# A change to a kernel

A Trainium2 kernel in raw Bass. Each change is traced through the code before it is run; then its result is given, and at the end why.

## The inputs

From the reference program:

~~~python
kernel_name = 'mk_gnn_preln_d1_gnn_r8_49c34e'
_drawn_inputs = setup_inputs
def setup_inputs(seed: int=0):
    np.random.seed(seed)
    _w = jnp.asarray
    def _rec_inputs():
        import jax
        import jax.numpy as jnp
        _gk = jax.random.key(seed)
        x = -0.000202 + 1 * jax.random.normal(jax.random.fold_in(_gk, 1), (12500, 128), jnp.float32)
        _s = jax.random.randint(jax.random.fold_in(_gk, 2), (200000,), 0, 12500, jnp.int32)
        _d = jax.random.randint(jax.random.fold_in(_gk, 3), (200000,), 0, 12500, jnp.int32)
        _loop = jnp.arange(12500, dtype=jnp.int32)
        src = jnp.concatenate([_s, _d, _loop])
        dst = jnp.concatenate([_d, _s, _loop])
        _o = jnp.argsort(dst, stable=True)
        src = src[_o]
        dst = dst[_o]
        edge_attr_64 = 0.000155561 + 1.00019 * jax.random.normal(jax.random.fold_in(_gk, 11), (412500, 64), jnp.float32)
        return (x, src, dst, edge_attr_64)
    x, src, dst, edge_attr_64 = _rec_inputs()
    def _L0_gnn_setup():
        import jax, jax.numpy as jnp
        import numpy as np
        N_NODES, N_EDGES = (6250, 75000)
        NODE_DIM, EDGE_DIM = (128, 64)
        H, HD = (4, 32)
        key = jax.random.key(seed)
        k = jax.random.split(key, 6)
        node_features = jax.random.normal(k[0], (N_NODES, NODE_DIM), jnp.float32)
        edge_indices = jax.random.randint(k[1], (2, N_EDGES), 0, N_NODES, jnp.int32)
        edge_features = jax.random.normal(k[2], (N_EDGES, EDGE_DIM), jnp.float32)
        W_node = jax.random.normal(k[3], (H * HD, NODE_DIM), jnp.float32) / np.sqrt(NODE_DIM).astype(np.float32)
        W_edge = jax.random.normal(k[4], (H * HD, EDGE_DIM), jnp.float32) / np.sqrt(EDGE_DIM).astype(np.float32)
        a = jax.random.normal(k[5], (H, 3 * HD), jnp.float32)
        return {'node_features': node_features, 'edge_indices': edge_indices, 'edge_features': edge_features, 'W_node': W_node, 'W_edge': W_edge, 'a': a}
    _L0_gnn_all = _L0_gnn_setup()
    _L0_gnn_in = {k: v for k, v in _L0_gnn_all.items() if k in ('W_node', 'W_edge', 'a')}
    del _L0_gnn_all
    return {'x': x, 'src': src, 'dst': dst, 'edge_attr_64': edge_attr_64, 'L0_gnn_W_node': _L0_gnn_in['W_node'], 'L0_gnn_W_edge': _L0_gnn_in['W_edge'], 'L0_gnn_a': _L0_gnn_in['a']}
def setup_inputs(seed=0):
    import zlib
    import numpy as np
    out = dict(_drawn_inputs(seed))
    spreads = {}
    factors = {}
    for name, (base, spread) in spreads.items():
        noise = np.random.default_rng([zlib.crc32(name.encode()), seed]).standard_normal(out[name].shape)
        drawn = base * np.exp(spread * noise) if base else spread * noise
        out[name] = jnp.asarray(drawn.astype(out[name].dtype))
    for name, factor in factors.items():
        out[name] = (out[name] * factor).astype(out[name].dtype)
    return out
~~~

## The kernel

This version passes the check below. Parts that the changes do not touch are left out, as marked.

~~~python
import concourse.bass as bass
from concourse import mybir
from contextlib import ExitStack
P = 128
N = 12500
E = 412500
D = 128
H = 4
HD = 32
K = 64
W = 98
NP = P * W
T = 3224
KB = 13
BLOCKS = T // KB
PAIRS2 = BLOCKS // 2
SLOTS = 4
HB = HD + 1
VAL = H * HB
ROW = VAL + H
COL = KB + 1
CL = 512
CE = P * T // CL
SENTINEL = 16000
BIG = 2.0 ** 126
EPS = 1e-5
NG = 7
STEPS = W // NG
UN = 8
ITERS = BLOCKS // UN
RING = 8
PIECES = 8
PT = T // PIECES
def graph_attention_kernel(nc, x, x_t, src, dstf, dst16, lasts, ends, first, ea, w_node, w_node_t, a_blk, we2,
                           ident_c, centre_c, cols_c, out):
    fp32, bf16, i32, i16 = mybir.dt.float32, mybir.dt.bfloat16, mybir.dt.int32, mybir.dt.int16
    ALU = mybir.AluOpType
    ACT = mybir.ActivationFunctionType
    ds = bass.ds
    rows = nc.dram_tensor("rows_scratch", [NP, ROW], fp32).ap()
    tnode_d = nc.dram_tensor("tnode_scratch", [NP, H], fp32).ap()
    rest_d = nc.dram_tensor("rest_scratch", [NP, 1], fp32).ap()
    tdst_d = nc.dram_tensor("tdst_scratch", [P * T + NP, H], fp32).ap()
    state_d = nc.dram_tensor("state_scratch", [P * T + 1, ROW], fp32).ap()
    ctx = ExitStack()
    with ctx:
        def sb(name, shape, dt):
            return ctx.enter_context(nc.sbuf_tensor(name, shape, dt))
        def ps(name, cols):
            return ctx.enter_context(nc.psum_tensor(name, [P, cols], fp32))
        def sem(name):
            return ctx.enter_context(nc.semaphore(name))
        big = sb("big", [P, T * H], fp32)
        td = big[:, :].rearrange("p (t h) -> p t h", h=H)
        hT = big[:, 0:NP]
        xr = big[:, 0:NP].rearrange("p (w d) -> p w d", d=D)
        idx = sb("idx", [P, 2, SLOTS * KB], i32)
        slots = sb("slots", [P, SLOTS * KB, ROW], fp32)
        V = sb("V", [P, 2, ROW * COL], fp32)
        R = sb("R", [P, 2, KB, ROW], fp32)
        eab = sb("eab", [P, 2, KB * P], fp32)
        pen = sb("pen", [P, BLOCKS, H, COL], bf16)
        pen_a = sb("pen_a", [P, T], bf16)
        att = sb("att", [P, H * COL], fp32)
        z = sb("z", [P, H * KB], fp32)
        z2 = sb("z2", [P, H * KB], fp32)
        dm = sb("dm", [P, H * KB], fp32)
# ... lines 68 to 76 left out
        cols = sb("cols", [P, W + 4], fp32)
        last_b = sb("last_b", [P, CL], fp32)
        half_n = sb("half_n", [P, W + 1], fp32)
        sgn = sb("sgn", [P, W + 1], fp32)
        chunk_i = sb("chunk_i", [P, W + 1], i32)
        within = sb("within", [P, W + 1], fp32)
        cnt = sb("cnt", [P, W + 1], fp32)
        deg = sb("deg", [P, W], fp32)
        none_f = sb("none_f", [P, W], fp32)
        pick = sb("pick", [P, W], fp32)
        put_i = sb("put_i", [P, W], i32)
        get_i = sb("get_i", [P, W], i32)
        rest = sb("rest", [P, W], fp32)
        tnode = sb("tnode", [P, W, H], fp32)
# ... lines 91 to 96 left out
        ends_s = sb("ends_s", [P, 4], fp32)
        first_i = sb("first_i", [P, 1], i32)
        t_first = sb("t_first", [P, H], fp32)
        x_first = sb("x_first", [P, D], fp32)
        rest_first = sb("rest_first", [P, 1], fp32)
        s_first = sb("s_first", [P, ROW], fp32)
        flag = sb("flag", [P, 8], fp32)
        fe_i = sb("fe_i", [P, 1], i32)
        fix_i = sb("fix_i", [P, 1], i32)
        assert UN % (2 * SLOTS) == 0 and BLOCKS % UN == 0 and T % PIECES == 0
        slot_flat = slots[:, :, :].rearrange("p a b -> p (a b)")
        sq = [slot_flat[:, k * NG * P:(k + 1) * NG * P] for k in range(2)]
        row_t = [slot_flat[:, 2 * NG * P + k * NG * ROW:2 * NG * P + (k + 1) * NG * ROW].rearrange("p (w r) -> p w r", r=ROW)
# ... lines 110 to 114 left out
        junk = pen[:, :, :, :].rearrange("p a b c -> p (a b c)")
        junk_a = [junk[:, k * CL:(k + 1) * CL] for k in range(9)]
        junk_v = [junk[:, 9 * CL + k * CE:9 * CL + (k + 1) * CE] for k in range(RING)]
        junk_w = V[:, 1, :].bitcast(bf16)[:, 0:T]
        A = ps("A", 2048)
# ... lines 120 to 126 left out
        WE = D + 2 * H
        proj = [(0, 3, ps_ae[0]), (3, 6, ps_ae[1]), (6, 7, ps_w)]
        loaded_x = [sem(f"loaded_x{k}") for k in range(STEPS)]
        loaded_w, loaded_ends, loaded_dst, loaded_lasts = (
            sem("loaded_w"), sem("loaded_ends"), sem("loaded_dst"), sem("loaded_lasts"))
        filled, tdst_filled, zeroed, zero_stored = sem("filled"), sem("tdst_filled"), sem("zeroed"), sem("zero_stored")
        half_done, w_done, w_copied, consts = sem("half_done"), sem("w_done"), sem("w_copied"), sem("consts")
        centre_done, squared, var_done, var_copied, std_done, projected, rows_ready = (
            sem("centre_done"), sem("squared"), sem("var_done"), sem("var_copied"), sem("std_done"),
            sem("projected"), sem("rows_ready"))
        rows_stored = [sem(f"rows_stored{k}") for k in range(2)]
        chunk_ready, chunk_dma, chunk_used = sem("chunk_ready"), [sem(f"chunk_dma{k}") for k in range(RING)], sem("chunk_used")
        put_ready, tnode_stored, scattered, rest_ready, rest_stored = (
            sem("put_ready"), sem("tnode_stored"), sem("scattered"), sem("rest_ready"), sem("rest_stored"))
        pen_a_done, pen_set, pen_done, first_dma, flags_done = (
            sem("pen_a_done"), sem("pen_set"), sem("pen_done"), sem("first_dma"), sem("flags_done"))
        td_dma = [sem(f"td_dma{k}") for k in range(PIECES)]
        idx_dma = [sem(f"idx_dma{k}") for k in range(2)]
        ea_dma = [sem(f"ea_dma{k}") for k in range(2)]
        gather_dma = [sem(f"gather_dma{k}") for k in range(SLOTS)]
        store_dma = [sem(f"store_dma{k}") for k in range(2)]
        ae_done, logits_done, d_ready, w_ready, a_ready, val_done, scanned, copied = (
            sem("ae_done"), sem("logits_done"), sem("d_ready"), sem("w_ready"), sem("a_ready"), sem("val_done"),
            sem("scanned"), sem("copied"))
        end_packed, end_t, mf_done, fac_done, sf_done, end_back, fix_gather, fix_max, fix_exp, fix_ready, fix_dma = (
            sem("end_packed"), sem("end_t"), sem("mf_done"), sem("fac_done"), sem("sf_done"), sem("end_back"),
            sem("fix_gather"), sem("fix_max"), sem("fix_exp"), sem("fix_ready"), sem("fix_dma"))
        get_dma = [sem(f"get_dma{k}") for k in range(STEPS)]
        slots_taken = sem("slots_taken")
        em_done, group_done, stored = sem("em_done"), sem("group_done"), sem("stored")
        x_again = [sem(f"x_again{k}") for k in range(STEPS // 2)]
        block = ctx.enter_context(nc.Block())
        def after(eng, s, v):
            if not (isinstance(v, int) and v <= 0):
                eng.wait_ge(s, v)
        def loop(eng, body):
            for q in range(UN):
                body(0, q)
            with eng.Fori(1, ITERS) as it:
                for q in range(UN):
                    body(it, q)
        EB = ITERS * UN
        hk = lambda a: a.rearrange("p (h t) -> p h t", h=H)
        vcols = lambda k: V[:, k, :].rearrange("p (c t) -> p c t", t=COL)
        mcols = lambda k: V[:, k, VAL * COL:ROW * COL]
        def tail_views():
            f = {}
            o = 0
            def take(n, parts=P):
                nonlocal o
                a = v_tail[0:parts, o:o + n]
                o += n
                return a
            f["pk"], f["pm"] = take(VAL), take(VAL)
            f["pw"], f["mk"] = take(P), take(P)
# ... lines 182 to 186 left out
            def more(n, parts=P):
                nonlocal q
                a = r0[0:parts, q:q + n]
                q += n
                return a
            f["mf4"], f["g1"], f["g2"], f["sf4"] = more(P + 1, H), more(P, H), more(P, H), more(P + 1, H)
            f["cf"] = more(ROW)
# ... lines 194 to 198 left out
            assert q <= KB * ROW
            return f
        @block.sync
        def _(sp):
            sp.dma_start(last_b[:, :], lasts.broadcast_to([P, CL])).then_inc(loaded_lasts, 16)
            sp.dma_start(cols[:, :], cols_c).then_inc(loaded_lasts, 16)
            for a, b in ((w_raw, w_node), (we_raw, we2), (a_sb, a_blk), (centre, centre_c), (ident, ident_c)):
                sp.dma_start(a[:, :], b).then_inc(loaded_w, 16)
            sp.dma_start(w_ext[:, 0:D], w_node_t).then_inc(loaded_w, 16)
            for g in range(STEPS):
                sp.dma_start(hT[:, g * NG * P:(g + 1) * NG * P], x_t[:, g * NG * P:(g + 1) * NG * P]).then_inc(loaded_x[g], 16)
            sp.dma_start(dst_s, dstf).then_inc(loaded_dst, 16)
            sp.dma_start(ends_s[:, :], ends).then_inc(loaded_ends, 16)
            sp.dma_start(first_i[:, :], first).then_inc(loaded_ends, 16)
            sp.wait_ge(zeroed, 1)
            sp.dma_start(state_d[P * T:P * T + 1, :], zero_row[:, :]).then_inc(zero_stored, 16)
            td_rows = tdst_d[0:P * T, :].rearrange("(p t) h -> p (t h)", p=P)
            sp.dma_start(idx[:, 0, :], src[:, 0:SLOTS * KB]).then_inc(idx_dma[0], 16)
            sp.wait_ge(filled, 1)
            for k in range(H):
                sp.wait_ge(centre_done, 8 + k)
                sp.dma_start(td_rows[:, k * T:(k + 1) * T], fill).then_inc(tdst_filled, 16)
            for g in range(STEPS):
                sp.wait_ge(rows_ready, g + 1)
                sp.dma_start(rows.rearrange("(p w) r -> p w r", p=P)[:, g * NG:(g + 1) * NG, :], row_t[g % 2]).then_inc(rows_stored[g % 2], 16)
                if g == 6:
                    sp.wait_ge(tdst_filled, 64)
                    for d in range(2):
                        sp.dma_start(eab[:, d, :], ea[d * P:(d + 1) * P, :]).then_inc(ea_dma[d], 16)
            sp.dma_start(tnode_d.rearrange("(p w) h -> p (w h)", p=P), tnode[:, :, :].rearrange("p w h -> p (w h)")).then_inc(tnode_stored, 16)
            sp.wait_ge(rest_ready, 1)
            sp.dma_start(rest_d.rearrange("(p w) a -> p (w a)", p=P), rest[:, :]).then_inc(rest_stored, 16)
            sp.wait_ge(scattered, 16 * W)
            for k in range(PIECES):
                a, b = k * PT * H, (k + 1) * PT * H
                sp.dma_start(big[:, a:b], td_rows[:, a:b]).then_inc(td_dma[k], 16)
            state_rows = state_d[0:P * T, :].rearrange("(p t) r -> p (t r)", p=P)
            def store(b, k):
                sp.wait_ge(copied, b + 1)
                sp.dma_start(state_rows[:, ds(b * (KB * ROW), KB * ROW)], R[:, k, :, :].rearrange("p t r -> p (t r)")).then_inc(store_dma[k], 16)
            def body(it, q):
                i = it * UN + q
                if q % SLOTS == 0:
                    j = it * 2 + q // SLOTS
                    after(sp, gather_dma[SLOTS - 1], j * (16 * KB))
                    sp.dma_start(idx[:, 1 - q // SLOTS, :], src[:, ds(j * (SLOTS * KB) + SLOTS * KB, SLOTS * KB)]).then_inc(idx_dma[1 - q // SLOTS], 16)
                if q % 2 == 0:
                    d = it * (UN // 2) + q // 2
                    sp.wait_ge(ae_done, d + 1)
                    sp.dma_start(eab[:, q // 2 % 2, :], ea[ds(d * P + 2 * P, P), :]).then_inc(ea_dma[q // 2 % 2], 16)
                if not (isinstance(i, int) and i == 0):
                    store(i - 1, 1 - q % 2)
            loop(sp, body)
            store(EB - 1, 1)
            sp.wait_ge(d_ready, EB)
            for m in range(STEPS // 2):
                a, b = m * 2 * NG, (m + 1) * 2 * NG
                sp.dma_start(xr[:, a:b, :], x.rearrange("(p w) d -> p w d", p=P)[:, a:b, :]).then_inc(x_again[m], 16)
            o = out[0:NP, :].rearrange("(p w) d -> p w d", p=P)
            for g in range(STEPS):
                sp.wait_ge(group_done, g + 1)
                sp.dma_start(o[:, g * NG:(g + 1) * NG, :], xr[:, g * NG:(g + 1) * NG, :]).then_inc(stored, 16)
            sp.wait_ge(stored, 16 * STEPS)
            sp.wait_ge(fix_dma, 16)
        @block.gpsimd
        def _(pool):
            def gather(buf, table, index, done):
                pool.indirect_dma_start(buf, None, table, bass.IndirectOffsetOnAxis(ap=index, axis=0)).then_inc(done, 16)
            def scatter(table, index, buf, done):
                pool.indirect_dma_start(table, bass.IndirectOffsetOnAxis(ap=index, axis=0), buf, None).then_inc(done, 16)
            nc.gpsimd.memset(minus_half[:, :], -0.5)
            pool.drain()
            pool.wait_ge(loaded_lasts, 32)
            nc.gpsimd.tensor_tensor(half_n[:, :], cols[:, 0:W + 1], minus_half[:, 0:1].broadcast_to([P, W + 1]), ALU.add).then_inc(half_done, 1)
            for k in range(W + 1):
                if k % 9 == 0:
                    pool.wait_ge(chunk_ready, k // 9 + 1)
                if k >= RING:
                    pool.wait_ge(chunk_used, k - RING + 1)
                gather(ring[:, k % RING, :], dst16[:, :], chunk_i[:, k:k + 1], chunk_dma[k % RING])
            pool.wait_ge(tdst_filled, 64)
            pool.wait_ge(put_ready, 1)
            for g in range(STEPS):
                pool.wait_ge(rows_ready, g + 1)
                for n in range(NG):
# ... lines 284 to 287 left out
            gather(t_first[:, :], tnode_d[:, :], first_i[:, 0:1], first_dma)
            for k in range(2):
                pool.wait_ge(rows_stored[k], 16 * (STEPS // 2))
            def body(it, q):
                s = q % SLOTS
                if s == 0:
                    pool.wait_ge(idx_dma[q // SLOTS], it * 16 + 16)
                after(pool, val_done, it * UN + q - SLOTS + 1)
                pool.sem_inc(slots_taken, 1)
                for j in range(KB):
                    gather(slots[:, s * KB + j, :], rows[:, :], idx[:, q // SLOTS, s * KB + j:s * KB + j + 1], gather_dma[s])
            loop(pool, body)
            pool.wait_ge(rest_stored, 16)
            gather(x_first[:, :], x[:, :], first_i[:, 0:1], first_dma)
            gather(rest_first[:, :], rest_d[:, :], first_i[:, 0:1], first_dma)
            pool.wait_ge(flags_done, 1)
            pool.wait_ge(zero_stored, 16)
            for k in range(2):
                pool.wait_ge(store_dma[k], 16 * (BLOCKS // 2))
            pool.wait_ge(val_done, BLOCKS)
            gather(s_first[:, :], state_d[:, :], fe_i[:, 0:1], fix_gather)
            for g in range(STEPS):
                if g >= 7:
                    pool.wait_ge(group_done, g - 6)
                for n in range(NG):
                    k = g * NG + n
                    gather(slots[:, k % 49, :], state_d[:, :], get_i[:, k:k + 1], get_dma[g])
            pool.wait_ge(fix_ready, 1)
            pool.wait_ge(stored, 16 * STEPS)
            scatter(out[:, :], fix_i[:, 0:1], x_first[:, :], fix_dma)
        @block.scalar
        def _(act):
            act.wait_ge(half_done, 1)
            act.wait_ge(loaded_lasts, 32)
            def count_chunks(m):
                for k in range(9 * m, 9 * m + 9):
                    nc.scalar.activation(junk_a[k % 9], last_b[:, :], ACT.Sign, bias=half_n[:, k:k + 1], scale=-1.0, accum_out=sgn[:, k:k + 1])
                act.drain()
                nc.scalar.activation(chunk_i[:, 9 * m:9 * m + 9], sgn[:, 9 * m:9 * m + 9], ACT.Copy, bias=CL / 2.0, scale=0.5).then_inc(chunk_ready, 1)
            def copy_weights():
                act.wait_ge(w_done, 1)
                act.wait_ge(consts, 1)
                nc.scalar.copy(w_ext[:, D:D + 2 * H], ps_x[:, 128:128 + 2 * H])
                nc.scalar.copy(w_att[0:K, 0:H], ps_x[0:K, 256:256 + H])
                nc.scalar.copy(w_att[K:2 * K, H:2 * H], ps_x[K:2 * K, 256:256 + H]).then_inc(w_copied, 1)
            def node_step(g):
                act.wait_ge(centre_done, g + 1)
                after(act, var_done, g - 1)
                nc.scalar.activation(sq[g % 2], centred[g % 2], ACT.Square)
                nc.scalar.activation(hT[:, g * NG * P:(g + 1) * NG * P], centred[g % 2], ACT.Relu).then_inc(squared, 1)
            def deviation(part):
                a, b = part * W // 2, (part + 1) * W // 2
                act.wait_ge(var_copied, part + 1)
                nc.scalar.activation(std[:, a:b], var_s[:, a:b], ACT.Sqrt).then_inc(std_done, 1)
            count_chunks(0)
            copy_weights()
            for g in range(STEPS):
                node_step(g)
                if g < 10:
                    count_chunks(g + 1)
            deviation(0)
            deviation(1)
            act.wait_ge(pen_a_done, 1)
            act.wait_ge(pen_set, 1)
            for h in range(H):
                last = nc.scalar.activation(pen[:, :, h, 1:COL], pen_a[:, :].rearrange("p (b t) -> p b t", t=KB), ACT.Relu)
            last.then_inc(pen_done, 1)
            def body(it, q):
                i = it * UN + q
                v = q % 2
                act.wait_ge(d_ready, i + 1)
                after(act, val_done, i - 1)
                nc.scalar.activation(w_exp[v], D1[:, v, :], ACT.Exp).then_inc(w_ready, 1)
                after(act, scanned, i)
                nc.scalar.activation(a_all.rearrange("p (h v t) -> p h v t", h=H, v=HB),
                                     D2[:, v, :].rearrange("p (h a t) -> p h a t", h=H, a=1).broadcast_to([P, H, HB, COL]),
                                     ACT.Exp).then_inc(a_ready, 1)
                if not (isinstance(i, int) and i == 0):
                    copy_state(i - 1, 1 - v, it, q)
            def copy_state(b, k, it, q):
                if isinstance(b, int):
                    after(act, store_dma[k], 16 * (b // 2))
                else:
                    after(act, store_dma[k], it * (8 * UN) + 16 * ((q - 1) // 2))
                nc.scalar.copy(R[:, k, :, :], vcols(k)[:, :, 1:COL].rearrange("p c t -> p t c")).then_inc(copied, 1)
            loop(act, body)
            act.wait_ge(scanned, EB)
            copy_state(EB - 1, 1, 0, 0)
            act.wait_ge(mf_done, 1)
            f = tail_views()
            nc.scalar.activation(f["e1"], f["e1"], ACT.Exp)
            nc.scalar.activation(f["e2"], f["e2"], ACT.Exp)
            nc.scalar.activation(f["g1"], f["g1"], ACT.Exp)
            nc.scalar.activation(f["g2"], f["g2"], ACT.Exp).then_inc(fac_done, 1)
            act.wait_ge(fix_max, 1)
            nc.scalar.activation(f["fx"], f["fx"], ACT.Exp).then_inc(fix_exp, 1)
            for g in range(STEPS):
                act.wait_ge(get_dma[g], 16 * NG)
                after(act, group_done, g - 1)
                k = g * NG % 49
                nc.scalar.activation(f["em"][g % 2], slots[:, k:k + NG, VAL:ROW], ACT.Exp, scale=-1.0).then_inc(em_done, 1)
        @block.vector
        def _(dve):
# ... lines 391 to 398 left out
            dve.drain().then_inc(filled, 1)
            dve.sem_inc(zeroed, 1)
            dve.sem_inc(consts, 1)
            def count_within(k):
                dve.wait_ge(chunk_dma[k % RING], 16 * (k // RING + 1))
                nc.vector.tensor_scalar(junk_v[k % RING], ring[:, k % RING, :], cols[:, k:k + 1], None, ALU.is_lt, ALU.add,
                                        accum_out=within[:, k:k + 1]).then_inc(chunk_used, 1)
            def variance(part):
                a, b = part * W // 2, (part + 1) * W // 2
                dve.wait_ge(var_done, 7 * (part + 1))
                nc.vector.tensor_scalar(var_s[:, a:b], var_p[part], 1.0 / D, EPS, ALU.mult, ALU.add).then_inc(var_copied, 1)
            def project_copy(g):
                dve.wait_ge(projected, g + 1)
                after(dve, rows_stored[g % 2], 16 * (g // 2))
                for a, b, bank in proj:
                    v = bank[:, 0:(b - a) * WE].rearrange("p (w r) -> p w r", r=WE)
# ... lines 415 to 468 left out
            dve.drain()
            for g in range(STEPS):
                project_copy(g)
            nc.vector.memset(pen[:, :, :, 0:1], -BIG).then_inc(pen_set, 1)
# ... lines 473 to 490 left out
            def targets(k):
                dve.wait_ge(td_dma[k], 16)
                a, b = k * PT, (k + 1) * PT
                if k == 0:
                    dve.wait_ge(first_dma, 16)
                    nc.vector.tensor_copy(td[:, 0, :], t_first[:, :])
                    dve.drain()
                for h in range(H):
                    nc.vector.tensor_tensor_scan(td[:, a:b, h], pen_a[:, a:b], td[:, a:b, h],
                                                 td[:, a - 1, h:h + 1] if k else -BIG, ALU.min, ALU.max)
            def logits(it, q):
                i = it * UN + q
                v = q % 2
                s = q % SLOTS
                dve.wait_ge(gather_dma[s], it * (32 * KB) + 16 * KB * (q // SLOTS + 1))
                nc.vector.tensor_tensor(hk(z[:, :]), slots[:, s * KB:(s + 1) * KB, VAL:ROW].rearrange("p t h -> p h t"),
                                        td[:, ds(i * KB, KB), :].rearrange("p t h -> p h t"), ALU.add)
                dve.drain()
                if v == 0:
                    dve.wait_ge(ae_done, it * (UN // 2) + q // 2 + 1)
                nc.vector.tensor_tensor(hk(z2[:, :]), hk(z[:, :]),
                                        ps_ae[q // 2 % 2][:, v * H * KB:(v + 1) * H * KB].rearrange("p (t h) -> p h t", h=H),
                                        ALU.add).then_inc(logits_done, 1)
                dve.drain()
                nc.vector.scalar_tensor_tensor(hk(att[:, :])[:, :, 1:COL], hk(z2[:, :]), 0.2, hk(z2[:, :]), ALU.mult, ALU.max)
                dve.drain()
                after(dve, copied, i - 1)
                nc.vector.tensor_tensor_scan(mcols(v), pen[:, ds(i, 1), :, :].rearrange("p a h t -> p (a h t)"), att[:, :], 0.0, ALU.min, ALU.max)
                dve.drain()
                after(dve, a_ready, i - 1)
                nc.vector.tensor_tensor(hk(D1[:, v, :]), hk(att[:, :])[:, :, 1:COL], hk(mcols(v))[:, :, 1:COL], ALU.subtract)
                nc.vector.tensor_tensor(hk(dm[:, :]), hk(mcols(v))[:, :, 0:KB], hk(mcols(v))[:, :, 1:COL], ALU.subtract)
                nc.vector.tensor_copy(hk(att[:, :])[:, :, 0:1], hk(mcols(v))[:, :, KB:COL])
                dve.drain()
                nc.vector.scalar_tensor_tensor(hk(D2[:, v, :])[:, :, 1:COL], pen[:, ds(i, 1), :, 1:COL].rearrange("p a h t -> p (a h) t"),
                                               -BIG, hk(dm[:, :]), ALU.add, ALU.add)
                dve.drain().then_inc(d_ready, 1)
            def sums(b, k, s, fresh):
                dve.wait_ge(w_ready, b + 1)
                v4 = vcols(k)[:, 0:VAL, :].rearrange("p (h v) t -> p h v t", h=H)
                nc.vector.tensor_tensor(v4[:, :, :, 1:COL],
                                        slots[:, s * KB:(s + 1) * KB, 0:VAL].rearrange("p t (h v) -> p h v t", h=H),
                                        w_exp[k].rearrange("p (h a t) -> p h a t", h=H, a=1).broadcast_to([P, H, HB, KB]),
                                        ALU.mult).then_inc(val_done, 1)
                if fresh:
                    nc.vector.memset(vcols(k)[:, 0:VAL, 0:1], 0.0)
                else:
                    nc.vector.tensor_copy(vcols(k)[:, 0:VAL, 0:1], vcols(1 - k)[:, 0:VAL, KB:COL])
                dve.drain()
                dve.wait_ge(a_ready, b + 1)
                nc.vector.tensor_tensor_scan(V[:, k, 0:VAL * COL], a_all, V[:, k, 0:VAL * COL], 0.0, ALU.mult, ALU.add).then_inc(scanned, 1)
            dve.wait_ge(pen_done, 1)
            targets(0)
            dve.drain()
            def body(it, q):
                first_block = isinstance(it, int) and q == 0
                logits(it, q)
                if isinstance(it, int) and q < PIECES - 1:
                    targets(q + 1)
                if not first_block:
                    sums(it * UN + q - 1, 1 - q % 2, (q - 1) % SLOTS, isinstance(it, int) and q == 1)
            loop(dve, body)
            dve.drain()
            sums(EB - 1, 1, SLOTS - 1, False)
            dve.drain()
            f = tail_views()
            endc = vcols(1)[:, :, KB:COL].rearrange("p c a -> p (c a)")
            hv = lambda a: a.rearrange("p (h v) -> p h v", h=H)
            wide = lambda a, n: a.rearrange("p (h b) -> p h b", b=1).broadcast_to([P, H, n])
            dve.wait_ge(copied, EB - 1)
            nc.vector.tensor_copy(hv(f["pk"][:, 0:D]), hv(endc[:, 0:VAL])[:, :, 0:HD])
            nc.vector.tensor_copy(f["pk"][:, D:VAL].rearrange("p (h b) -> p h b", b=1), hv(endc[:, 0:VAL])[:, :, HD:HB])
            nc.vector.tensor_copy(hv(f["pm"][:, 0:D]), wide(endc[:, VAL:ROW], HD))
            nc.vector.tensor_copy(f["pm"][:, D:VAL], endc[:, VAL:ROW])
            nc.vector.tensor_copy(f["pw"], flag[:, 3:4].broadcast_to([P, P]))
            dve.wait_ge(store_dma[0], 16 * (BLOCKS // 2))
            nc.vector.memset(f["mf"], 0.0)
            nc.vector.memset(f["mf4"], 0.0)
# ... lines 569 to 575 left out
            dve.drain()
            nc.vector.tensor_tensor_scan(f["mf"][:, 1:P + 1], f["mk"], pm_t, 0.0, ALU.min, ALU.max)
            nc.vector.tensor_tensor_scan(f["mf4"][:, 1:P + 1], f["mk"][0:H, :], pm4, 0.0, ALU.min, ALU.max)
            dve.drain()
            nc.vector.tensor_tensor(f["e1"], f["mf"][:, 0:P], f["mf"][:, 1:P + 1], ALU.subtract)
# ... lines 581 to 645 left out
        def _(pe):
# ... lines 647 to 651 left out
            def centring(g):
                pe.wait_ge(loaded_x[g], 16)
                after(pe, squared, g - 1)
                for a, b in ((0, 512), (512, NG * P)):
                    last = mm(centred[g % 2][:, a:b], centre[:, :], hT[:, g * NG * P + a:g * NG * P + b], start=True, stop=True)
                last.then_inc(centre_done, 1)
            centring(0)
            pe.wait_ge(w_copied, 1)
            for g in range(STEPS):
                if g + 1 < STEPS:
                    centring(g + 1)
                pe.wait_ge(squared, g + 1)
# ... lines 664 to 666 left out
            pe.wait_ge(var_copied, 2)
            for g in range(STEPS):
                after(pe, rows_ready, g)
                for a, b, bank in proj:
                    for n in range(a, b):
                        last = mm(bank[:, (n - a) * WE:(n - a + 1) * WE], hT[:, (g * NG + n) * P:(g * NG + n + 1) * P], w_ext[:, :],
                                  start=True, stop=True)
                last.then_inc(projected, 1)
            pe.wait_ge(rows_ready, STEPS)
            def body(it, q):
                if q % 2 == 0:
                    k = q // 2 % 2
                    pe.wait_ge(ea_dma[k], it * 32 + 16 * (q // 4 + 1))
                    after(pe, logits_done, it * UN + q - 2)
                    for n in range(KB):
                        last = mm(ps_ae[k][:, n * 2 * H:(n + 1) * 2 * H], eab[:, k, n * P:(n + 1) * P], w_att[:, :], start=True, stop=True)
                    last.then_inc(ae_done, 1)
            loop(pe, body)
            f = tail_views()
            pe.wait_ge(end_packed, 1)
# ... lines 687 to 695 left out
def kernel(**inputs):
    import numpy as _np
    import concourse.bacc as _bacc
    from concourse import mybir as _mybir
    from concourse.bass_utils import run_bass_kernel_spmd as _run
    x = _np.asarray(inputs["x"])
    src = _np.asarray(inputs["src"])
    dst = _np.asarray(inputs["dst"])
    ea = _np.asarray(inputs["edge_attr_64"])
    w_node = _np.asarray(inputs["L0_gnn_W_node"])
    w_edge = _np.asarray(inputs["L0_gnn_W_edge"])
    att = _np.asarray(inputs["L0_gnn_a"])
    f4 = _np.float32
    xp = _np.zeros((NP, D), f4)
    xp[:N] = x
    xt = xp.reshape(P, W, D).transpose(2, 1, 0).reshape(D, NP)
    srcp = _np.zeros(P * T, _np.int32)
    srcp[:E] = src
    dstp = _np.full(P * T, SENTINEL, _np.int32)
    dstp[:E] = dst
    dst2 = dstp.reshape(P, T)
    dst512 = dstp.reshape(CL, CE)
    ends = _np.full((P, 4), -1.0, f4)
    ends[1:, 0] = dst2[:-1, -1]
    ends[:, 1] = dst2[:, 0]
    ends[:, 2] = dst2[:, -1]
    ends[:-1, 3] = dst2[1:, 0]
    eap = _np.zeros((P * T, K), f4)
    eap[:E] = ea
    eat = eap.reshape(P, PAIRS2, KB, 2, K).transpose(1, 3, 4, 2, 0).reshape(PAIRS2 * P, KB * P)
    eat = _np.concatenate([eat, _np.zeros((2 * P, KB * P), f4)])
    a_blk = _np.zeros((P, 3 * H), f4)
    for h in range(H):
        for k in range(3):
            a_blk[h * HD:(h + 1) * HD, k * H + h] = att[h, k * HD:(k + 1) * HD]
    cols = _np.zeros((P, W + 4), f4)
    cols[:, :W + 1] = _np.arange(P)[:, None] * W + _np.arange(W + 1)[None, :]
    cols[:, W + 1] = _np.arange(P) * T
    cols[:, W + 2] = NP + _np.arange(P)
    given = {
        "x": xp, "x_t": xt, "src": _np.concatenate([srcp.reshape(P, T), _np.zeros((P, SLOTS * KB), _np.int32)], axis=1), "dstf": dst2.astype(f4), "dst16": dst512.astype(_np.int16),
        "lasts": dst512[:, -1].astype(f4).reshape(1, CL), "ends": ends, "first": dst2[:, 0:1], "ea": eat,
        "w_node": w_node, "w_node_t": w_node.T, "a_blk": a_blk, "we2": _np.concatenate([w_edge, w_edge], axis=1),
        "ident": _np.eye(P, dtype=f4), "centre": (_np.eye(P) - 1.0 / P).astype(f4), "cols": cols,
    }
    nc = _bacc.Bacc("TRN2", target_bir_lowering=False, num_devices=1)
    arrays, args = {}, []
    for name, a in given.items():
        a = _np.ascontiguousarray(a)
        arrays[f"in_{name}_dram"] = a
        args.append(nc.dram_tensor(f"in_{name}_dram", a.shape, _mybir.dt.from_np(a.dtype), kind="ExternalInput").ap())
    args.append(nc.dram_tensor("out_0_dram", (NP + P, D), _mybir.dt.float32, kind="ExternalOutput").ap())
    graph_attention_kernel(nc, *args)
    r = _run(nc, [arrays], core_ids=[0])
    return r.results[0]["out_0_dram"][:N]
~~~

## The check

Each version is built for the chip and then run in the instruction-level simulator with its race detector on. The run must end, and the outputs must be finite and agree with the reference within bounds. A version can fail by a data race, a semaphore race, a deadlock, NaN or inf, wrong values, a read of memory that it has not written, or a refusal by the build. The simulator fills memory that was never written with NaN and refuses most reads of bytes that still belong to an earlier tile. The race detector takes semaphore waits and drains, with what follows from them, as order. Queue order serves between TensorE's matmuls and transposes, except in the row-tile case below; on another engine it does not order a compute instruction's write after an earlier compute instruction's read, whatever the distance. It also counts as data races, when nothing orders them, two engines on one PSUM bank and 32-partition quadrant, reads included; two matmuls from different row tiles of one tiling mode into one bank and quadrant; and two Pool instructions in which different Q7 cores both read or both write the same 16 partitions, the cores being counted from each operand's start partition. A wait on an engine's compute instruction covers its earlier compute instructions. Most reads of SBUF or PSUM bytes last written under another tensor's name are refused, padding included.

## Change 1, to the kernel above

~~~diff
--- before.py
+++ after.py
@@ -29,9 +29,11 @@
 UN = 8
 ITERS = BLOCKS // UN
 RING = 8
+SINGLES = (3, 7)
+SINGLE_JOBS = {0: [(0, 0, 25, 19)], 1: [(0, 44, 25, 19)], 2: [(0, 88, 23, 17)], 4: [(1, 0, 25, 19)], 5: [(1, 44, 25, 19)], 6: [(1, 88, 23, 17)]}
 PIECES = 8
 PT = T // PIECES
-def graph_attention_kernel(nc, x, x_t, src, dstf, dst16, lasts, ends, first, ea, w_node, w_node_t, a_blk, we2,
+def graph_attention_kernel(nc, x, x_t, src, dstf, dst16, lasts, ends, first, single, ea, w_node, w_node_t, a_blk, we2,
                            ident_c, centre_c, cols_c, out):
     fp32, bf16, i32, i16 = mybir.dt.float32, mybir.dt.bfloat16, mybir.dt.int32, mybir.dt.int16
     ALU = mybir.AluOpType
@@ -55,6 +57,7 @@
         hT = big[:, 0:NP]
         xr = big[:, 0:NP].rearrange("p (w d) -> p w d", d=D)
         idx = sb("idx", [P, 2, SLOTS * KB], i32)
+        sidx = sb("sidx", [1, len(SINGLES), P], i32)
         slots = sb("slots", [P, SLOTS * KB, ROW], fp32)
         V = sb("V", [P, 2, ROW * COL], fp32)
         R = sb("R", [P, 2, KB, ROW], fp32)
@@ -144,6 +147,10 @@
         idx_dma = [sem(f"idx_dma{k}") for k in range(2)]
         ea_dma = [sem(f"ea_dma{k}") for k in range(2)]
         gather_dma = [sem(f"gather_dma{k}") for k in range(SLOTS)]
+        sidx_dma = [sem(f"sidx_dma{k}") for k in range(len(SINGLES))]
+        row_dma = {(k, m, e): sem(f"row_dma_{e}{k}_{m}") for k, jobs in SINGLE_JOBS.items() for m, _, _, _ in jobs
+                   for e in ("sp", "act")}
+        sidx_taken, single_turn = sem("sidx_taken"), sem("single_turn")
         store_dma = [sem(f"store_dma{k}") for k in range(2)]
         ae_done, logits_done, d_ready, w_ready, a_ready, val_done, scanned, copied = (
             sem("ae_done"), sem("logits_done"), sem("d_ready"), sem("w_ready"), sem("a_ready"), sem("val_done"),
@@ -159,12 +166,40 @@
         def after(eng, s, v):
             if not (isinstance(v, int) and v <= 0):
                 eng.wait_ge(s, v)
+        def by_single(i):
+            return (i % UN in SINGLES or (i and i + UN in [a + i - i % UN for a in SINGLES])) and i > 0
+        def pool_steps(i):
+            return KB - 1 if by_single(i) else KB
+        def gathered(it, q):
+            s = q % SLOTS
+            lap = sum(pool_steps(UN + b) for b in range(UN) if b % SLOTS == s)
+            done = sum(pool_steps(b) for b in range(q + 1) if b % SLOTS == s)
+            if isinstance(it, int) and it == 0:
+                return 16 * done
+            one = sum(pool_steps(UN + b) for b in range(q + 1) if b % SLOTS == s)
+            zero = sum(pool_steps(b) for b in range(UN) if b % SLOTS == s)
+            return it * (16 * lap) + 16 * (zero + one - lap)
+        def single_rows(eng, m, p0, n, done):
+            slot = SINGLES[m] % SLOTS
+            for a in range(p0, p0 + n, 16):
+                b = min(a + 16, p0 + n)
+                _, at = nc.values_load_multi_w_load_instructions(
+                    sidx[0:1, m, a:b], engines=(eng.engine,), min_val=0, max_val=NP - 1,
+                    skip_runtime_bounds_check_because="node numbers of the input")
+                for j in range(b - a):
+                    eng.dma_start(slots[a + j:a + j + 1, slot * KB + KB - 1, :], rows[ds(at[j], 1), :]).then_inc(done, 16)
+        def late(it, m, q):
+            return isinstance(it, int) and (it + (1 if SINGLES[m] <= q else 0)) * UN + SINGLES[m] >= EB
+        def single_lap(it, m, q):
+            return it + (1 if SINGLES[m] <= q else 0)
         def loop(eng, body):
             for q in range(UN):
                 body(0, q)
-            with eng.Fori(1, ITERS) as it:
+            with eng.Fori(1, ITERS - 1) as it:
                 for q in range(UN):
                     body(it, q)
+            for q in range(UN):
+                body(ITERS - 1, q)
         EB = ITERS * UN
         hk = lambda a: a.rearrange("p (h t) -> p h t", h=H)
         vcols = lambda k: V[:, k, :].rearrange("p (c t) -> p c t", t=COL)
@@ -214,6 +249,8 @@
             sp.dma_start(state_d[P * T:P * T + 1, :], zero_row[:, :]).then_inc(zero_stored, 16)
             td_rows = tdst_d[0:P * T, :].rearrange("(p t) h -> p (t h)", p=P)
             sp.dma_start(idx[:, 0, :], src[:, 0:SLOTS * KB]).then_inc(idx_dma[0], 16)
+            for m in range(len(SINGLES)):
+                sp.dma_start(sidx[:, m, :], single[:, m * P:(m + 1) * P]).then_inc(sidx_dma[m], 16)
             sp.wait_ge(filled, 1)
             for k in range(H):
                 sp.wait_ge(centre_done, 8 + k)
@@ -232,6 +269,15 @@
             for k in range(PIECES):
                 a, b = k * PT * H, (k + 1) * PT * H
                 sp.dma_start(big[:, a:b], td_rows[:, a:b]).then_inc(td_dma[k], 16)
+            for k in range(2):
+                sp.wait_ge(rows_stored[k], 16 * (STEPS // 2))
+            for m in range(len(SINGLES)):
+                sp.wait_ge(sidx_dma[m], 16)
+            sp.sem_inc(single_turn, 1)
+            for q in range(UN):
+                for m, p0, n, _ in SINGLE_JOBS.get(q, ()):
+                    if SINGLES[m] <= q:
+                        single_rows(sp, m, p0, n, row_dma[q, m, "sp"])
             state_rows = state_d[0:P * T, :].rearrange("(p t) r -> p (t r)", p=P)
             def store(b, k):
                 sp.wait_ge(copied, b + 1)
@@ -240,7 +286,10 @@
                 i = it * UN + q
                 if q % SLOTS == 0:
                     j = it * 2 + q // SLOTS
-                    after(sp, gather_dma[SLOTS - 1], j * (16 * KB))
+                    if q:
+                        sp.wait_ge(gather_dma[SLOTS - 1], gathered(it, SLOTS - 1))
+                    elif not (isinstance(it, int) and it == 0):
+                        sp.wait_ge(gather_dma[SLOTS - 1], gathered(it - 1, UN - 1))
                     sp.dma_start(idx[:, 1 - q // SLOTS, :], src[:, ds(j * (SLOTS * KB) + SLOTS * KB, SLOTS * KB)]).then_inc(idx_dma[1 - q // SLOTS], 16)
                 if q % 2 == 0:
                     d = it * (UN // 2) + q // 2
@@ -248,6 +297,19 @@
                     sp.dma_start(eab[:, q // 2 % 2, :], ea[ds(d * P + 2 * P, P), :]).then_inc(ea_dma[q // 2 % 2], 16)
                 if not (isinstance(i, int) and i == 0):
                     store(i - 1, 1 - q % 2)
+                for m, p0, n, _ in SINGLE_JOBS.get(q, ()):
+                    if not late(it, m, q):
+                        lap = single_lap(it, m, q)
+                        sp.wait_ge(sidx_dma[m], lap * 16 + 16)
+                        after(sp, val_done, lap * UN + SINGLES[m] - SLOTS + 1)
+                        sp.sem_inc(single_turn, 1)
+                        single_rows(sp, m, p0, n, row_dma[q, m, "sp"])
+                for m, a in enumerate(SINGLES):
+                    if q == a % UN:
+                        lap = it + 1 if a < UN else it
+                        if not (isinstance(it, int) and (lap * UN + a >= EB or lap == 0)):
+                            after(sp, sidx_taken, lap * len(SINGLES) - len(SINGLES) + m + 1)
+                            sp.dma_start(sidx[:, m, :], single[:, ds(lap * (len(SINGLES) * P) + m * P, P)]).then_inc(sidx_dma[m], 16)
             loop(sp, body)
             store(EB - 1, 1)
             sp.wait_ge(d_ready, EB)
@@ -294,7 +356,8 @@
                     pool.wait_ge(idx_dma[q // SLOTS], it * 16 + 16)
                 after(pool, val_done, it * UN + q - SLOTS + 1)
                 pool.sem_inc(slots_taken, 1)
-                for j in range(KB):
+                i = it * UN + q
+                for j in range(pool_steps(i if isinstance(i, int) else UN + q)):
                     gather(slots[:, s * KB + j, :], rows[:, :], idx[:, q // SLOTS, s * KB + j:s * KB + j + 1], gather_dma[s])
             loop(pool, body)
             pool.wait_ge(rest_stored, 16)
@@ -364,12 +427,30 @@
                                      ACT.Exp).then_inc(a_ready, 1)
                 if not (isinstance(i, int) and i == 0):
                     copy_state(i - 1, 1 - v, it, q)
+                for m, p0, n_sp, n in SINGLE_JOBS.get(q, ()):
+                    if not late(it, m, q):
+                        lap = single_lap(it, m, q)
+                        act.wait_ge(sidx_dma[m], lap * 16 + 16)
+                        after(act, val_done, lap * UN + SINGLES[m] - SLOTS + 1)
+                        act.sem_inc(single_turn, 1)
+                        single_rows(act, m, p0 + n_sp, n, row_dma[q, m, "act"])
+                        if p0 + n_sp + n == P:
+                            act.sem_inc(sidx_taken, 1)
             def copy_state(b, k, it, q):
                 if isinstance(b, int):
                     after(act, store_dma[k], 16 * (b // 2))
                 else:
                     after(act, store_dma[k], it * (8 * UN) + 16 * ((q - 1) // 2))
                 nc.scalar.copy(R[:, k, :, :], vcols(k)[:, :, 1:COL].rearrange("p c t -> p t c")).then_inc(copied, 1)
+            for k in range(2):
+                act.wait_ge(rows_stored[k], 16 * (STEPS // 2))
+            for m in range(len(SINGLES)):
+                act.wait_ge(sidx_dma[m], 16)
+            act.sem_inc(single_turn, 1)
+            for q in range(UN):
+                for m, p0, n_sp, n in SINGLE_JOBS.get(q, ()):
+                    if SINGLES[m] <= q:
+                        single_rows(act, m, p0 + n_sp, n, row_dma[q, m, "act"])
             loop(act, body)
             act.wait_ge(scanned, EB)
             copy_state(EB - 1, 1, 0, 0)
@@ -502,7 +583,14 @@
                 i = it * UN + q
                 v = q % 2
                 s = q % SLOTS
-                dve.wait_ge(gather_dma[s], it * (32 * KB) + 16 * KB * (q // SLOTS + 1))
+                dve.wait_ge(gather_dma[s], gathered(it, q))
+                if by_single(i if isinstance(i, int) else UN + q):
+                    for k, jobs in SINGLE_JOBS.items():
+                        for m, _, n_sp, n_act in jobs:
+                            if SINGLES[m] % UN == q:
+                                lap = it if SINGLES[m] < UN else it - 1
+                                dve.wait_ge(row_dma[k, m, "sp"], lap * (16 * n_sp) + 16 * n_sp)
+                                dve.wait_ge(row_dma[k, m, "act"], lap * (16 * n_act) + 16 * n_act)
                 nc.vector.tensor_tensor(hk(z[:, :]), slots[:, s * KB:(s + 1) * KB, VAL:ROW].rearrange("p t h -> p h t"),
                                         td[:, ds(i * KB, KB), :].rearrange("p t h -> p h t"), ALU.add)
                 dve.drain()
@@ -720,6 +808,13 @@
     ends[:, 1] = dst2[:, 0]
     ends[:, 2] = dst2[:, -1]
     ends[:-1, 3] = dst2[1:, 0]
+    last_step = srcp.reshape(P, BLOCKS, KB)[:, :, KB - 1]
+    single = _np.zeros((ITERS + 1, len(SINGLES), P), _np.int32)
+    for it in range(ITERS):
+        for m, a in enumerate(SINGLES):
+            if it * UN + a < BLOCKS:
+                single[it, m] = last_step[:, it * UN + a]
+    single = single.reshape(1, -1)
     eap = _np.zeros((P * T, K), f4)
     eap[:E] = ea
     eat = eap.reshape(P, PAIRS2, KB, 2, K).transpose(1, 3, 4, 2, 0).reshape(PAIRS2 * P, KB * P)
@@ -734,7 +829,7 @@
     cols[:, W + 2] = NP + _np.arange(P)
     given = {
         "x": xp, "x_t": xt, "src": _np.concatenate([srcp.reshape(P, T), _np.zeros((P, SLOTS * KB), _np.int32)], axis=1), "dstf": dst2.astype(f4), "dst16": dst512.astype(_np.int16),
-        "lasts": dst512[:, -1].astype(f4).reshape(1, CL), "ends": ends, "first": dst2[:, 0:1], "ea": eat,
+        "lasts": dst512[:, -1].astype(f4).reshape(1, CL), "ends": ends, "first": dst2[:, 0:1], "single": single, "ea": eat,
         "w_node": w_node, "w_node_t": w_node.T, "a_blk": a_blk, "we2": _np.concatenate([w_edge, w_edge], axis=1),
         "ident": _np.eye(P, dtype=f4), "centre": (_np.eye(P) - 1.0 / P).astype(f4), "cols": cols,
     }
~~~

### Trace

1. The diff, hunk by hunk.
- Constants: `SINGLES = (3, 7)` and `SINGLE_JOBS`, plus a new argument `single`.
- A new SBUF tensor `sidx` [1, 2, 128] i32.
- New semaphores: `sidx_dma` (2), `row_dma` (12), `sidx_taken`, `single_turn`.
- Helpers: `by_single`, `pool_steps`, `gathered`, `single_rows`, `late`, `single_lap`.
- `loop`: the dynamic loop now ends at `ITERS - 1`, and a last unrolled lap `body(ITERS - 1, q)` follows. All users of `loop` (SP, Pool, ACT, DVE, PE) are affected.
- SP: `sidx` loads, waits before the loop, a new wait count on `gather_dma[3]`, row DMAs into `slots`, `sidx` reloads.
- Pool: `pool_steps` gathers per block.
- ACT: row DMAs and `sidx_taken` increments.
- DVE `logits`: waits on `gathered` and `row_dma`.
- Host: builds the `single` array.

2. Block and slot numbers. T = 3224 and KB = 13 give BLOCKS = 248, so ITERS = 31. `by_single` holds for i % 8 in {3, 7}; its second clause needs a = 8 + i % 8, which never matches. Both singles use slot 3, whose last row is 3·13 + 12 = 51. Pool gathers 12 rows there and 13 elsewhere.

3. Do the `gathered` counts fit? For slot 3, lap = 24. At it = 0 they are 192 (q = 3) and 384 (q = 7); at a later lap, it·384 + 192 and it·384 + 384. For slot 0, lap = 26 and q = 4 gives it·416 + 416. Pool issues exactly these. SP's wait at q = 0 is `gathered(it - 1, UN - 1)` = it·384, all of slot 3's previous gathers. These counts close.

4. Do the row jobs cover the 128 partitions? m = 0: SP 0..24, ACT 25..43, SP 44..68, ACT 69..87, SP 88..110, ACT 111..127. m = 1 is the same. DVE waits on all six semaphores of its m at lap·(16·n) + 16·n, so every row is full before `logits` reads row 51. The parts before the loop issue nothing, since 3 <= q fails for q = 0..2 and 7 <= q fails for q = 4..6.

5. Can a row be overwritten while still read? For m = 1, `val_done` >= lap·8 + 4 means block 3's multiply is done; for m = 0, lap·8 means the previous block 7. The slot's other reader, the logit add, comes before that multiply with drains between. Slot memory also served as staging, but SP and ACT both wait for `rows_stored` of both parities, as Pool does. Part of that staging layout is left out. Closed on the printed lines.

6. Is `sidx` reload ordered? SP reloads m = 0 at q = 3 after `sidx_taken` >= 2·it + 1. ACT increments it after its third job, following its register loads; SP's own loads come earlier in its stream and feed the DMAs it has issued. The host array has 32 laps, and lap 31 is skipped by the int test. How the detector treats a register load before a DMA write on one sequencer is not settled by the Trainium skill; it stays a small risk.

7. Do the early laps run? Block 3 needs SP body 2, which waits `copied` >= 2. ACT body 2 supplies that after `d_ready` 3 and `scanned` 2, from DVE body 2. DVE body 3 then waits for rows that SP and ACT issue at the end of their body 2. For m = 1, `val_done` 4 comes from `sums(3)` in DVE body 4, which needs `w_ready` 4 and `a_ready` 4 from ACT body 3. No cycle. A middle lap, it = 15, repeats this with 8·15 added.

8. The last lap: `body(ITERS - 1, q)` passes the Python integer 30. Which bodies test `isinstance(it, int)` to mean the first lap? SP and ACT use `isinstance(i, int) and i == 0`, and i = 240, so they still store and copy block 239. `copy_state` with integer b = 239 waits 16·119 = 1904 on `store_dma[1]`, the right count.

9. DVE's body is not touched by the diff: `first_block = isinstance(it, int) and q == 0`. At it = 30, q = 0 this is true. Then `if not first_block: sums(...)` skips `sums(239)`. Also `isinstance(it, int) and q < PIECES - 1` reruns `targets(1)` at this point, whose `td_dma` wait is already met; and `isinstance(it, int) and q == 1` would make `sums(240)` fresh, clearing the carry.

10. What do the semaphores hold then? Sums through 238 have run, so `val_done` = `scanned` = 239. `sums(238)` ran in DVE body (29, 7).

11. ACT body (30, 0), i = 240: `d_ready` >= 241 is met by `logits(240)`; `val_done` >= 239 is met; `w_ready` becomes 241. Next, `after(act, scanned, i)` waits for 240 while it stands at 239. ACT halts here, before `a_ready` 241 and before `copy_state(239)`, so `copied` stays at 239 (blocks 0..238).

12. DVE body (30, 1), i = 241: could it supply the missing scan? Its `logits` comes first. Slot 1's gathers for block 241 need `val_done` >= 238, met. `ae_done` needs a wait only where v == 0. Then `after(dve, copied, i - 1)` asks for `copied` >= 240. That is the increment of `copy_state(239)`, behind ACT's halted wait. DVE halts before `sums(240)`.

13. Could anything else raise `scanned`? Only `sums` increments it, on DVE. Even past the `copied` wait, `sums(240)` would wait `a_ready` >= 241, which sits behind the same ACT wait. The cycle is closed twice: ACT waits for DVE's scan, DVE waits for ACT's copy. SP stops as well at `store(239)` with `copied` >= 240.

14. Other users. PE's body and Pool's body use no int test for the first lap except `pool_steps(i if isinstance(i, int) ...)`, which is right at i = 240..247. The `sidx` tile is 1 KiB per partition. DMA rows of [1, 136] fp32 with a register row offset into `rows` and a fixed partition of `slots` are plain copies on SP and ACT, legal by the Trainium skill's DMA page, and `rows` was stored before the waits.

15. Weighing. The skipped `sums(239)` stops the run on every schedule at lap 30, before the fresh carry could give wrong values. The `sidx` reload is only a possible complaint of the detector. The forecast is a hang: ACT at `scanned` >= 240 and DVE at `copied` >= 240.

Verdict before the run: it deadlocks (chance of passing: 3 in 100).

### Result

The version deadlocked.

~~~text
DeadlockException: Deadlock detected!
simulate(): machine quiescent with 8 timeline(s) still parked — deadlock:
  Core 0: ACT waits for DVE, DVE waits for ACT.
  The program has branches, so an instruction said to be still to come may never run.
  Core 0: ACT is stuck at I-7552 (Activation, kernel.py:425): scanned (Sem195) is 239 and must be >= 240. DVE I-9600 (TensorScalarPtr, kernel.py:629) would add 1, but comes 15 instructions after I-9581, where DVE is stuck; 7 more instructions would add to it.
  Core 0: DVE is stuck at I-9581 (TensorScalarPtr, kernel.py:606): copied (Sem196) is 239 and must be >= 240. ACT I-7554 (TensorCopy, kernel.py:444) would add 1, but comes 1 instruction after I-7552, where ACT is stuck; 8 more instructions would add to it.
  Core 0: PL is stuck at I-5082 (EventSemaphore, just before kernel.py:328): val_done (Sem194) is 239 and must be >= 240. DVE I-9596 (TensorTensor, kernel.py:619) would add 1, but comes 12 instructions after I-9581, where DVE is stuck; 7 more instructions would add to it.
  Core 0: SP is stuck at I-2449 (DMACopy, kernel.py:284): copied (Sem196) is 239 and must be >= 240. ACT I-7554 (TensorCopy, kernel.py:444) would add 1, but comes 1 instruction after I-7552, where ACT is stuck; 8 more instructions would add to it.
  Core 0: PE is stuck at I-10464 (EventSemaphore, just before kernel.py:770): ea_dma1 (Sem166) is 976 and must be >= 992. SP I-2813 (DMACopy, kernel.py:297) would add 16, but comes 108 instructions after I-2449, where SP is s
~~~

## Trying a fix

Steps 9, 11 and 12 found it: DVE's bare `isinstance(it, int)` takes lap 30 for the first, skipping `sums(239)`. Hence ACT lacks `scanned` 240 and DVE lacks `copied` 240, both at 239. All three tests need `it == 0`; the last message line is cut.

~~~diff
--- before.py
+++ after.py
@@ -632,10 +632,11 @@
             dve.drain()
             def body(it, q):
-                first_block = isinstance(it, int) and q == 0
+                first_lap = isinstance(it, int) and it == 0
+                first_block = first_lap and q == 0
                 logits(it, q)
-                if isinstance(it, int) and q < PIECES - 1:
+                if first_lap and q < PIECES - 1:
                     targets(q + 1)
                 if not first_block:
-                    sums(it * UN + q - 1, 1 - q % 2, (q - 1) % SLOTS, isinstance(it, int) and q == 1)
+                    sums(it * UN + q - 1, 1 - q % 2, (q - 1) % SLOTS, first_lap and q == 1)
             loop(dve, body)
             dve.drain()
~~~

At lap 30, `sums(239)` now raises `scanned` to 240, ACT copies block 239 and DVE passes `copied`; the carry stays and `targets` is not rerun. The other counts close at integer 30. The hang may have hidden a race: SP reloads `sidx` after its own register loads with no printed wait for those. Passing is more likely than not. Chance of passing: 66 in 100.

The patched version passed the check.

The pass confirms that the integer test on DVE was the fault, and that the `sidx` reload named in the forecast draws no complaint from the check; the patched version was not run on a chip. The patch cures the fault: it adds no wait and keeps the unrolled last lap and the row copies. The terms for `targets` and the fresh carry were not tried alone.

## Why change 1 failed

A test for the first lap must be false on every other lap that is unrolled. The rule comes from the code: `loop` used to pass an integer only in `body(0, q)` and a register on all later laps, so `isinstance(it, int)` was enough. A chip would hang too: the waits cannot be met, and the Trainium skill's page on debugging hangs gives unsatisfiable semaphore waits as a cause.

The trace in hindsight. The forecast was right. Step 9 decided it by applying the integer test to lap 30, and steps 10 to 13 hold as the run showed.

Step 9 also named the fresh carry and the repeated `targets(1)`; the patched version has neither, since all three conditions now require the first lap. The doubt in step 6 about the `sidx` reload is settled for the checker only: the repair leaves those lines alone and the patched version passed. Step 5 rested partly on the staging layout that is left out, and said so.

To carry over. When a change unrolls a further lap of a loop whose bodies detect the first lap by `isinstance(it, int)`, check every such test in every engine's body with the new integer, including bodies that the diff does not touch.
